# A change to a kernel

A Trainium2 kernel in raw Bass. Each change is traced through the code before it is run; then its result is given, and at the end why.

## The inputs

From the reference program:

~~~python
kernel_name = 'mk_sandwich_d1_jaxref_r4_c83c6a'
~~~

The reference program's inputs, by name, type and shape:

~~~text
L0_attn_x: float32 [1, 4096, 512]
L0_attn_A_log: float32 [512, 16]
L0_attn_D_skip: float32 [512]
L0_attn_W_x: float32 [512, 96]
L0_attn_W_dt: float32 [64, 512]
L0_attn_b_dt: float32 [512]
L0_ffn_gate_w: float32 [512, 8]
L0_ffn_w1: float32 [8, 512, 2048]
L0_ffn_b1: float32 [8, 2048]
L0_ffn_w2: float32 [8, 2048, 512]
L0_ffn_b2: float32 [8, 512]
L0_ffn_wd: float32 [8, 512, 32]
L0_ffn_wu: float32 [8, 32, 512]
L0_ffn_sw1: float32 [512, 2048]
L0_ffn_sb1: float32 [2048]
L0_ffn_sw2: float32 [2048, 512]
L0_ffn_sb2: float32 [512]
L0_ffn_swd: float32 [512, 32]
L0_ffn_swu: float32 [32, 512]
~~~

## The kernel

This version passes the check below. Parts that the changes do not touch are left out, as marked.

~~~python
from contextlib import ExitStack
import concourse.bass as bass
from concourse import mybir
F32 = mybir.dt.float32
F32R = mybir.dt.float32r
I32 = mybir.dt.int32
ALU = mybir.AluOpType
ACT = mybir.ActivationFunctionType
AXX = mybir.AxisListType.X
P = 128
T, D = 4096, 512
NS, RANK = 16, 64
DT = D // P
CH = 512
CT = CH // P
NCH = T // CH
NT = T // P
E, K = 8, 2
CAP = int(T * 1.25 / E)
SLOTS = K * CAP
FF, LR = 4 * D, 32
FC = FF // P
# ... lines 23 to 26 left out
def after(eng, sem, value):
    if isinstance(value, int) and value <= 0:
        return
    eng.wait_ge(sem, value)
# ... lines 31 to 33 left out
def prepare(nc, sem, const, early, x, A_log, D_skip, W_x, W_dt, b_dt, dt_d, dtx_d, bc_d, xT_d):
    ident, A_neg, eps, Dg = const["ident"], const["A_neg"], const["eps"], const["Dg"]
    NX = RANK + 2 * NS
    XR = 3
    with ExitStack() as ctx:
        def sb(name, shape, dt=F32):
            return ctx.enter_context(nc.sbuf_tensor(name, shape, dt))
# ... lines 41 to 46 left out
        half = sb("a_minus_half", [P, CT])
# ... lines 48 to 51 left out
        u, w1, low, lg = (sb(n, [P, DT, CH]) for n in ("a_u", "a_w1", "a_low", "a_lg"))
        dt, dx = ring("a_dt", 2, [P, DT, CH]), ring("a_dx", 2, [P, DT, CH])
        psT = [ctx.enter_context(nc.psum_tensor(f"a_psT{q}", [P, CH], F32)) for q in range(2)]
        psX = ctx.enter_context(nc.psum_tensor("a_psX", [P, CH], F32))
        psZ = ctx.enter_context(nc.psum_tensor("a_psZ", [P, DT, CH], F32))
# ... lines 57 to 65 left out
        s_az, s_u, s_w1, s_lg, s_low, s_r, s_dt, s_dx = (
# ... lines 67 to 70 left out
        def steps(lead, lag):
            return range(-lead, NCH + lag)
        @block.sync
        def _(sp):
# ... lines 75 to 122 left out
        def _(pool):
# ... lines 124 to 142 left out
        def _(act):
# ... lines 144 to 190 left out
        def _(dve):
# ... lines 192 to 239 left out
        def _(pe):
            def turn(c):
                pe.wait_ge(s_xn, (c + 1) * CT)
                for d in range(DT):
                    after(pe, s_xnT, c * DT + d - 1)
                    for t in range(CT):
                        last = nc.tensor.transpose(psT[d % 2][:, t * P:(t + 1) * P],
                                                   xn[c % XR][:, t, d * P:(d + 1) * P], ident[:, :])
                    last.then_inc(s_xT, 1)
            def step_size(c):
                pe.wait_ge(s_xpT, c + 1)
                after(pe, s_r, c)
                for d in range(DT):
                    last = nc.tensor.matmul(psZ[:, d, :], wdt[:, d * P:(d + 1) * P], xpT[c % 2][:, :],
                                            start=True, stop=True)
                last.then_inc(s_z, 1)
            def project(c):
                after(pe, s_xpT, c)
                for d in range(DT):
                    pe.wait_ge(s_xnT, c * DT + d + 1)
                    last = nc.tensor.matmul(psX[0:NX, :], wx[:, d, :], xnT[c % XR][:, d, :],
                                            start=(d == 0), stop=(d == DT - 1))
                last.then_inc(s_xp, 1)
# ... lines 263 to 283 left out
NU = NS * DT
U_RING, PR_RING = 6, 5
U_LEAD = 5
J = FC + 1
BT = 4
FB = T // (BT * P) - 1
# ... lines 290 to 306 left out
def mix(nc, sem, const, early, x, dt_d, dtx_d, bc_d, xT_d, w, ws_d, lgT_d, x1_d, xt_d, sh_d):
    ident, A_neg, mv1, Dg = const["ident"], const["A_neg"], const["mv_x1"], const["Dg"]
# ... lines 309 to 311 left out
    with ExitStack() as ctx:
        def sb(name, shape, dt=F32):
            return ctx.enter_context(nc.sbuf_tensor(name, shape, dt))
# ... lines 315 to 329 left out
        carry, b1T = few[:, 0:NU], few[:, NU:NU + FC]
# ... lines 331 to 333 left out
        sd, rstd, nmr, sd2, rstd2, nmr2, half = (
            few[:, NU + FC + (14 + i) * CT:NU + FC + (15 + i) * CT] for i in range(7))
        psA = [ctx.enter_context(nc.psum_tensor(f"b_psA{q}", [P, CH], F32)) for q in range(2)]
        psY = ctx.enter_context(nc.psum_tensor("b_psY", [P, CT, P], F32))
        psH = ctx.enter_context(nc.psum_tensor("b_psH", [P, CH], F32))
        psS = [ctx.enter_context(nc.psum_tensor(f"b_psS{t}", [P, D], F32)) for t in range(BT)]
        s_c0, s_half = sem("b_carry_zero"), sem("b_minus_half")
        s_dA, s_u, s_h, s_cd, s_pd, s_y, s_yc = (
            sem(f"b_{n}") for n in ("dA", "u", "h", "carry", "hC", "y_added", "pass_added"))
        s_ys, s_st, s_mv, s_sd, s_rs, s_nm, s_yn, s_st2, s_mv1, s_sd2, s_rs2, s_nm2 = (
# ... lines 344 to 349 stand in the diff
        s_xn, s_T, s_xhi, s_xlo = (sem(f"b_{n}") for n in ("x_normed", "x_turned", "x_hi", "x_lo"))
        s_xt = [sem(f"b_xt_stored{q}") for q in range(2)]
        s_w1 = [sem(f"b_w1_loaded{k}") for k in range(W1_RING)]
        s_w2 = [sem(f"b_w2_loaded{k}") for k in range(W2_RING)]
        s_mm1, s_ev, s_g, s_h0a, s_h0, s_hh, s_hl, s_mm2, s_yev = (
# ... lines 355 to 361 left out
        s_whs, s_wls = ([sem(f"b_w_{n}_stored{q}") for q in range(2)] for n in ("hi", "lo"))
# ... lines 363 to 391 left out
        def _(sp):
# ... lines 393 to 482 left out
        def _(act):
# ... lines 484 to 554 left out
            def split_hi(i):
# ... lines 556 to 558 left out
                nc.scalar.copy(halves(hh, i), raw_pair(i)).then_inc(s_wh, 1)
            def static_hi():
                act.wait_ge(s_stat, 5 * 16)
                nc.scalar.copy(L1h[:, :, 0:L3].rearrange("p a (g n) -> p a g n", g=3),
                               wd_raw.unsqueeze(2).to_broadcast([P, DT, 3, LR])).then_inc(s_lhi, 1)
                nc.scalar.copy(L1h[:, :, L3:L3 + E], gate_raw).then_inc(s_lhi, 1)
                nc.scalar.copy(L2[:, :], wu_raw).then_inc(s_lhi, 1)
            for g in range(END):
# ... lines 567 to 571 left out
                if g == NU:
                    act.wait_ge(s_bias, 32)
                    nc.scalar.mul(b2bc[:, :], b2bc[:, :], SHARE).then_inc(s_b02, 1)
# ... lines 575 to 602 left out
        def _(dve):
            nc.vector.memset(carry[:, :], 0.0).then_inc(s_c0, 1)
            dve.wait_ge(s_c0, 1)
            def recur(g):
# ... lines 607 to 611 left out
                nc.vector.tensor_tensor_scan(psA[q][:, :], psA[q][:, :], u[g % U_RING][:, :],
                                             carry[:, k:k + 1], ALU.mult, ALU.add).then_inc(s_h, 1)
# ... lines 614 to 634 left out
            def x_lo(b, t):
                dve.wait_ge(s_xhi, b * BT + t + 1)
                cols = slice(t * P, (t + 1) * P)
                nc.vector.tensor_tensor(Xl[:, :, cols], psH[:, :].rearrange("p (a b) -> p a b", a=DT),
                                        Xh[:, :, cols].bitcast(F32), ALU.subtract).then_inc(s_xlo, 1)
            def low_rank_lo(b):
                dve.wait_ge(s_h0a, b + 1)
                third = slice(2 * LR, L3)
# ... lines 643 to 649 stand in the diff
                    dve.wait_ge(s_T, min(b + 2, FB + 1) * BT)
                    dve.wait_ge(s_xt[t - 2], min(b + 2, FB + 1) * (BT // 2) * 16)
                nc.vector.scalar_tensor_tensor(yst[t][:, :], psS[t][:, :], SHARE, b2bc[:, :], ALU.mult, ALU.add)\
                    .then_inc(s_yev, 1)
            def static_lo():
                dve.wait_ge(s_stat, 5 * 16)
                dve.wait_ge(s_lhi, 3)
                nc.vector.tensor_tensor(L1l[:, :, 0:L3].rearrange("p a (g n) -> p a g n", g=3),
                                        wd_raw.unsqueeze(2).to_broadcast([P, DT, 3, LR]),
                                        L1h[:, :, 0:L3].rearrange("p a (g n) -> p a g n", g=3).bitcast(F32),
                                        ALU.subtract).then_inc(s_llo, 1)
                nc.vector.tensor_tensor(L1l[:, :, L3:L3 + E], gate_raw, L1h[:, :, L3:L3 + E].bitcast(F32),
                                        ALU.subtract).then_inc(s_llo, 1)
                nc.vector.tensor_tensor(L2[LR:2 * LR, :], wu_raw[LR:2 * LR, :], L2[LR:2 * LR, :].bitcast(F32),
                                        ALU.subtract).then_inc(s_l2, 1)
# ... lines 665 to 690 left out
        def _(pool):
# ... lines 692 to 700 left out
            def h_lo(b, j):
# ... lines 702 to 706 left out
                nc.gpsimd.tensor_tensor(hl[:, o, :], hb[:, k, :], hh[:, o, :].bitcast(F32),
                                        ALU.subtract).then_inc(s_hl, 1)
            def inverse(c):
# ... lines 710 to 712 left out
                nc.gpsimd.tensor_scalar(nmr[:, :], mv[:, :, 0], -1.0, None, ALU.mult).then_inc(s_neg, 1)
                pool.wait_ge(s_sd, c + 1)
                nc.gpsimd.tensor_tensor(rstd[:, :], sd[:, :], half[:, :], ALU.pow).then_inc(s_rs, 1)
                pool.wait_ge(s_neg, c + 1)
                pool.wait_ge(s_rs, c + 1)
                nc.gpsimd.tensor_tensor(nmr[:, :], nmr[:, :], rstd[:, :], ALU.mult).then_inc(s_nm, 1)
# ... lines 719 to 723 left out
            def inverse_x1(b):
# ... lines 725 to 728 left out
                nc.gpsimd.tensor_scalar(nmr2[:, :], mv1[:, rows, 0], -1.0, None, ALU.mult).then_inc(s_neg2, 1)
                pool.wait_ge(s_sd2, b + 1)
                nc.gpsimd.tensor_tensor(rstd2[:, :], sd2[:, :], half[:, :], ALU.pow).then_inc(s_rs2, 1)
                pool.wait_ge(s_neg2, b + 1)
                pool.wait_ge(s_rs2, b + 1)
                nc.gpsimd.tensor_tensor(nmr2[:, :], nmr2[:, :], rstd2[:, :], ALU.mult).then_inc(s_nm2, 1)
# ... lines 735 to 759 left out
            def load_first():
# ... lines 761 to 763 left out
                for part, a in enumerate(const["weights"]["W1"]):
                    nc.gpsimd.dma_start(a[:, 0:AHEAD, :, :].rearrange("p j a f -> p j (a f)"),
                                        ws_d[0:AHEAD, :, part, :].rearrange("j p x -> p j x")).then_inc(s_first, 16)
            nc.gpsimd.memset(half[:, :], -0.5).then_inc(s_half, 1)
# ... lines 768 to 796 left out
        def _(pe):
            def add(g):
# ... lines 799 to 802 left out
                for t in range(CT):
                    last = nc.tensor.matmul(psY[:, t, :], pr[g % PR_RING][:, t * P:(t + 1) * P], ident[:, :],
                                            start=(n == 0 and t == 0), stop=False, is_transpose=True,
                                            skip_group_check=True)
                last.then_inc(s_y, 1)
            def add_skip(s):
                pe.wait_ge(s_sk, (s + 1) * 16)
                for t in range(CT):
                    last = nc.tensor.matmul(psY[:, t, :], sk[:, t * P:(t + 1) * P], Dg[:, s % DT, :],
                                            start=False, stop=True, skip_group_check=True)
                last.then_inc(s_yc, 1)
            def turn(b, t):
# ... lines 815 to 819 left out
                for d in range(DT):
                    last = nc.tensor.transpose(psH[:, d * P:(d + 1) * P], xn[t % 2][:, d * P:(d + 1) * P], ident[:, :])
                last.then_inc(s_T, 1)
            def up(b, j):
# ... lines 824 to 834 left out
                for d in range(DT):
                    for i, (a, v) in enumerate(((wh, Xh), (wh, Xl), (wl, Xh))):
                        last = nc.tensor.matmul(out, a[:, d, :], v[:, d, :],
                                                start=(d == 0 and i == 0), stop=(d == DT - 1 and i == 2))
                last.then_inc(s_mm1, 1)
            def down(b, j):
                if j == 0:
                    after(pe, s_yev, b * BT)
                    pe.wait_ge(s_h0, b + 1)
                    for t in range(BT):
                        last = nc.tensor.matmul(psS[t][:, :], hh0[:, t * P:(t + 1) * P], L2[:, :], start=True, stop=False)
                else:
# ... lines 847 to 849 left out
                    w2h, w2l = w2[n % W2_RING][:, 0, :], w2[n % W2_RING][:, 1, :]
                    for t in range(BT):
                        cols = slice(t * P, (t + 1) * P)
# ... lines 853 to 859 stand in the diff
                    if g % NS == NS - 1:
                        add_skip(g // NS)
# ... lines 862 to 873 left out
SB = T // (BT * P)
ST = SLOTS // P
# ... lines 876 to 879 left out
RING = 4
FRONT, FRONT_0 = (2, 6, 10, 14), (15, 16)
BATCH = 8
BATCHES = K * NT // BATCH
BATCH_AT = (6, 7, 8, 9, 10, 11, 12, 12)
PICKED = 4 + 6 * K
TRAIL = 2
REST_AT = (1, 3)
# ... lines 888 to 899 left out
def expert_weights(nc):
    spent, whole = ExitStack(), ExitStack()
    def sb(name, shape, dt, where):
        return where.enter_context(nc.sbuf_tensor(name, shape, dt))
# ... lines 904 to 911 left out
def experts(nc, sem, const, w, ws_d, lgT_d, x1_d, xt_d, acc_d, w_d, out_d):
    ident, eps, mv1 = const["ident"], const["eps"], const["mv_x1"]
    wgt = const["wgt"]
    with ExitStack() as ctx:
        def sb(name, shape, dt=F32, where=ctx):
            return where.enter_context(nc.sbuf_tensor(name, shape, dt))
# ... lines 918 to 931 left out
        raw = [sb(f"raw{q}", [P, 512]) for q in range(RING)]
# ... lines 933 to 938 left out
        RB = sb("RB", [P, K, NT, E], F32, rt)
        U, ones = sb("U", [P, P], F32, rt), sb("ones", [P, P], F32, rt)
        lg = sb("lg", [P, NT, E], F32, rt)
        m8, r8, w8 = sb("m8", [P, NT], F32, rt), sb("r8", [P, NT], F32, rt), sb("w8", [P, E], F32, rt)
        mx, pos = sb("mx", [P, K, NT], F32, rt), sb("pos", [P, K, NT], F32, rt)
        tok, tok_f = sb("tok", [P, NT], I32, rt), sb("tok_f", [P, NT], F32, rt)
# ... lines 945 to 947 left out
        high1 = sb("high_one_hot", [P, 2, BATCH, E * ST], F32R, rt)
        count_i = RA[:, :, :, :].rearrange("p k t e -> p (k t e)").bitcast(I32)[:, 0:P]
        weight_rows = ones[0:K * NT, :]
        late = RB[:, 1, :, :].rearrange("p t e -> p (t e)").bitcast(I32)
# ... lines 952 to 964 left out
        b1T, b1e = biases[:, 0:(E + 1) * FC], biases[:, (E + 1) * FC:(E + 2) * FC]
# ... lines 966 to 972 left out
        half = mv1[:, 0, :]
# ... lines 974 to 978 left out
        psH = [ctx.enter_context(nc.psum_tensor(f"c_psH{q}", [P, 512], F32)) for q in range(2)]
        psT = [ctx.enter_context(nc.psum_tensor(f"c_psT{q}", [P, DT, P], F32)) for q in range(2)]
        psY = [ctx.enter_context(nc.psum_tensor(f"c_psY{t}", [P, D], F32)) for t in range(BT)]
# ... lines 982 to 987 left out
        s_spare, s_slots, s_sidx, s_share = (
            sem(f"c_{n}") for n in ("spare_rows", "slot_rows", "scatter_rows", "share"))
        s_whi, s_wlo = sem("c_weights_hi"), sem("c_weights_lo")
        s_bin, s_bt, s_b1, s_b2 = (sem(f"c_{n}") for n in ("b1_in", "b1_turned", "b1", "b2"))
        s_T, s_xhi, s_xlo = (sem(f"c_{n}") for n in ("turned", "x_hi", "x_lo"))
        s_mm1, s_gelu, s_hhi, s_hlo, s_mm2, s_yev = (
            sem(f"c_{n}") for n in ("hidden", "gelu", "h_hi", "h_lo", "mm2", "y_out"))
        s_lin, s_lT, s_lg = (sem(f"c_{n}") for n in ("logits_in", "logits_turned", "logits"))
        s_rc, s_v, s_ex, s_cum, s_rows, s_low, s_high, s_add, s_idx = (
            sem(f"c_{n}") for n in ("router_consts", "router_step", "router_exp", "cumulated",
                                    "rows", "low_one_hot", "high_one_hot", "slots_added", "expert_slots"))
        s_heq = sem("c_high_equal")
        s_cf, s_st = sem("c_counts"), sem("c_slot_tokens")
        s_b1e = sem("c_b1_expert")
        g_sp, g_pool, g_pe, g_act, g_dve = (sem(f"c_gate_{n}") for n in ("sp", "pool", "pe", "act", "dve"))
# ... lines 1003 to 1013 left out
        def unit(g=None, m=None):
            i = g if m is None else PAIRS + m
            return i, TG2 if m is None else 1
        def tiles_before(i):
            return i * TG2 if i <= PAIRS else PAIRS * TG2 + i - PAIRS
        def last_y(m):
            return yst[Y_TILE[1][m]] if m < BT else sums_of[m]
# ... lines 1021 to 1026 stand in the diff
            o, n = EB[k]
            return dict(B=e * 3 + 1 + k, t0=e * ST + BT + o, x0=e * ST + o, n=n, gathered=True, e=e, k=k)
        X_OF = (2, 0, 1)
        def piece(wset, w_):
            W1, W2, WD, WU = wset
            r = raw[w_ % RING]
            if w_ < 2:
                a = slice(2 * w_, 2 * w_ + 2)
                v = r[:, 0:2 * LR].rearrange("p (a n) -> p a n", a=2)
                hi, lo = (m[:, a, 0:L3].rearrange("p a (g n) -> p a g n", g=3) for m in (L1h, L1l))
                return (WD.rearrange("(a p) n -> p a n", p=P)[:, a, :], v, hi, lo,
                        v.unsqueeze(2).to_broadcast([P, 2, 3, LR]))
            if w_ < 4:
                a = slice((w_ - 2) * 256, (w_ - 1) * 256)
                return WU[:, a], r[0:L3, 0:256], L2[:, a], L2[0:LR, a], r[0:L3, 0:256]
            j = (w_ - 4) // 2
            if w_ % 2 == 0:
                v = r[:, :].rearrange("p (a n) -> p a n", a=DT)
                return (W1.rearrange("(a p) f -> p a f", p=P)[:, :, j * P:(j + 1) * P], v,
                        W1h[:, j, :, :], W1l[:, j, :, :], v)
            return W2[j * P:(j + 1) * P, :], r[:, :], W2h[:, j, :], W2l[:, j, :], r[:, :]
        def group_of(j):
            return [j in k for k in GROUPS].index(True)
        def pieces_of(j):
            return range(0, 4) if j == 0 else range(2 + 2 * j, 4 + 2 * j)
        def weights_of(e):
            def at(a):
                return a[bass.ds(e, 1), :, :].rearrange("o r c -> (o r) c")
            return at(w["w1"]), at(w["w2"]), at(w["wd"]), at(w["wu"])
        def first_piece(s):
            return (s - 1) * PIECES
        def first_round(s):
            return (s - 1) * (PIECES // RING)
        SHARED_W = (w["sw1"], w["sw2"], w["swd"], w["swu"])
# ... lines 1061 to 1068 left out
        def step_after(k, pair, row):
            steps = {}
# ... lines 1071 to 1079 left out
        def _(sp):
            def load_chunk(s, wset, j):
                for w_ in pieces_of(j):
                    pass_gate(sp, s_wlo, first_piece(s) + w_ - RING + 1, g_sp)
                    src, view = piece(wset, w_)[:2]
                    if w_ in (2, 3):
                        for g in range(2):
                            sp.dma_start(view[g * LR:(g + 1) * LR, :], src).then_inc(s_raw[w_ % RING], 16)
                        view = view[2 * LR:L3, :]
                    sp.dma_start(view, src).then_inc(s_raw[w_ % RING], 16)
            def load_pieces(s, wset):
                for j in range(J):
                    load_chunk(s, wset, j)
            def bias2(e, at):
                pass_gate(sp, s_b2w, at["t0"], g_sp)
                sp.dma_start(b2bc[:, :], w["b2"][bass.ds(e, 1), :].rearrange("o d -> (o d)").partition_broadcast(P))\
                    .then_inc(s_b2, 16)
            sp.dma_start(raw[0][:, 0:P], w["b1"].rearrange("e (c p) -> (e c) p", p=P)).then_inc(s_bin, 16)
            sp.dma_start(raw[1][0:FC, 0:P], w["sb1"].rearrange("(c p) -> c p", p=P)).then_inc(s_bin, 16)
# ... lines 1099 to 1105 stand in the diff
                load_pieces(e + 1, weights_of(e))
                bias2(e, expert(e, 0))
            def load_pair(g):
# ... lines 1109 to 1116 left out
            sp.wait_ge(s_wlo, first_piece(E) + PIECES)
            sp.wait_ge(s_mm1, (expert(E - 1, 0)["B"] + 1) * J)
# ... lines 1119 to 1122 left out
            for g in range(PAIRS):
# ... lines 1124 to 1127 left out
                if g == 5:
                    sp.wait_ge(s_mm1, (expert(E - 1, 1)["B"] + 1) * J)
# ... lines 1130 to 1135 left out
        def _(act):
            def convert(s, w_, used=None):
                _, _, hi, _, view = piece(SHARED_W, w_)
                act.wait_ge(s_raw[w_ % RING],
                            (first_round(s) + w_ // RING + 1 + 2 * s * (w_ % RING > 1)) * 16)
                if used is not None:
                    act.wait_ge(s_mm2, used)
                nc.scalar.copy(hi, view).then_inc(s_whi, 1)
# ... lines 1144 to 1146 left out
            def x_hi(at, xb, used, t):
                act.wait_ge(s_T, at["x0"] + t + 1)
                if used is not None:
                    after(act, s_mm1, used)
                nc.scalar.copy(X[xb][0][:, :, t * P:(t + 1) * P], psT[t % 2][:, :, :]).then_inc(s_xhi, 1)
            def weigh_bias(at, t):
# ... lines 1153 to 1162 left out
                nc.scalar.mul(out, b2bc[:, :], scale).then_inc(s_b2w, 1)
# ... lines 1164 to 1175 left out
            def run(at, b1, nxt=None, wset=None, rest=None, extra=None, weigh=True, front=FRONT):
                G, n = at["B"] * J, at["n"]
                for j in range(J):
                    act.wait_ge(s_mm1, G + j + 1)
                    after(act, s_hlo, G + j)
                    if j == 0:
                        nc.scalar.activation(h32[0:L3, 0:n * P], psH[0][0:L3, 0:n * P], ACT.Gelu).then_inc(s_gelu, 1)
                    else:
                        nc.scalar.activation(h32[:, 0:n * P], psH[j % 2][:, 0:n * P], ACT.Gelu,
# ... lines 1185 to 1205 stand in the diff
                nc.scalar.activation(lg[:, :, :], lg[:, :, :], ACT.Exp).then_inc(s_ex, 1)
            def store_weights():
                act.wait_ge(s_wT, 1)
                nc.scalar.copy(weight_rows, psT[1][0:K * NT, 0, :]).then_inc(s_wTc, 1)
                act.wait_ge(s_wTc, 1)
# ... lines 1211 to 1217 stand in the diff
                pass_gate(act, s_gelu, expert(e, 0)["B"] * J, g_act)
                nc.scalar.copy(b1e[:, :], b1T[:, bass.ds(e * FC, FC)]).then_inc(s_b1e, 1)
                act.wait_ge(s_b1e, e + 1)
                run(expert(e, 0), b1e, nxt=nxt(e, 1), rest=(e + 1, expert(e - 1, 2) if e else shared(SB - 1)))
                run(expert(e, 1), b1e, nxt=nxt(e, 2), extra=step_after(1, norm_pair, norm_rows) if last else None)
                if last:
                    run(expert(e, 2), b1e, extra=step_after(2, norm_pair, norm_rows), weigh=False)
                else:
                    run(expert(e, 2), b1e, nxt=nxt(e + 1, 0), wset=e + 2)
            for e in range(E - 1):
                expert_blocks(e)
            expert_blocks(E - 1, last=True)
            nc.scalar.activation(sd[:, 0, 1:2], eps, ACT.Sqrt)
            for m in range(BT, LASTS):
                i, _ = unit(m=m)
                act.wait_ge(d_mv, tiles_before(i) + 1)
                nc.scalar.activation(sd[:, i % 4, 0:1], mv[:, i % 4, 0:1, 1], ACT.Sqrt, bias=eps).then_inc(d_sd, 1)
# ... lines 1235 to 1247 stand in the diff
                nc.gpsimd.indirect_dma_start(
                    out=xrow[t % 2][:, :], out_offset=None, in_=xt_d[:, :],
                    in_offset=bass.IndirectOffsetOnAxis(ap=idx[:, EB[k][0] + t:EB[k][0] + t + 1], axis=0),
# ... lines 1251 to 1270 left out
            def scatter(e, k):
                at = expert(e, k)
# ... lines 1273 to 1284 left out
            def load_shared(k):
                a, n = GROUPS[k][0] - 1, len(GROUPS[k])
                for part, (m1, m2) in enumerate(((W1h, W2h), (W1l, W2l))):
                    if k >= AHEAD:
                        nc.gpsimd.dma_start(m1[:, a:a + n, :, :].rearrange("p j a f -> p j (a f)"),
                                            ws_d[a:a + n, :, part, :].rearrange("j p x -> p j x")).then_inc(s_pre[k], 16)
# ... lines 1291 to 1299 left out
            nc.gpsimd.iota(tok[:, :], [[P, NT]], base=1, channel_multiplier=1).then_inc(s_rc, 1)
# ... lines 1301 to 1306 left out
            nc.gpsimd.tensor_copy(tok_f[:, :], tok[:, :]).then_inc(s_cf, 1)
            nc.gpsimd.tensor_copy(count_f[:, :], count_i).then_inc(s_cf, 1)
            nc.gpsimd.affine_select(out=U[:, :], in_=U[:, :], compare_op=ALU.is_gt, fill=0.0,
                                    base=0, pattern=[[1, P]], channel_multiplier=-1).then_inc(s_rc, 1)
# ... lines 1311 to 1328 stand in the diff
                gathers(e, 2, range(2))
                scatter(e, 0)
                gathers(e, 2, range(2, 4))
                gather_weights(e, 2)
                slots_known(e + 1)
# ... lines 1334 to 1345 stand in the diff
                q = i % 4
                pool.wait_ge(d_mv, tiles_before(i) + n)
                after(pool, d_n, tiles_before(i - 3) if i >= 4 else 0)
                nc.gpsimd.tensor_scalar(sd[:, q, 0:n], mv[:, q, 0:n, 1], EPS, None, ALU.add).then_inc(d_sd, 1)
                nc.gpsimd.tensor_scalar(nm[:, q, 0:n], mv[:, q, 0:n, 0], -1.0, None, ALU.mult).then_inc(d_neg, 1)
                pool.wait_ge(d_sd, i + 1)
                nc.gpsimd.tensor_tensor(rs[:, q, 0:n], sd[:, q, 0:n], half[:, 0:n], ALU.pow).then_inc(d_rs, 1)
                pool.wait_ge(d_neg, i + 1)
                pool.wait_ge(d_rs, i + 1)
                nc.gpsimd.tensor_tensor(nm[:, q, 0:n], nm[:, q, 0:n], rs[:, q, 0:n], ALU.mult).then_inc(d_nm, 1)
            def gather_last(m):
                col = EB[1][0] + m
                pool.wait_ge(s_mm1, expert(E - 1, 2)["B"] * J + m + 2)
# ... lines 1359 to 1376 left out
            nc.gpsimd.memset(half[:, :], -0.5).then_inc(d_half, 1)
# ... lines 1378 to 1397 left out
        def _(dve):
            def x_lo(at, xb, t):
                dve.wait_ge(s_xhi, at["x0"] + t + 1)
                cols = slice(t * P, (t + 1) * P)
                nc.vector.tensor_tensor(X[xb][1][:, :, cols], psT[t % 2][:, :, :], X[xb][0][:, :, cols].bitcast(F32),
                                        ALU.subtract).then_inc(s_xlo, 1)
            def leave(at, t):
                dve.wait_ge(s_mm2, (at["B"] + 1) * J)
# ... lines 1406 to 1412 stand in the diff
                    after(dve, s_mm2, G + j - 1 if j >= 2 else G)
                    dve.wait_ge(s_gelu, G + j + 1)
                    if j == 0:
                        two, third = ((slice(*r), a[1]) for r in ((0, 2 * LR), (2 * LR, L3)))
                        nc.vector.tensor_copy(hh[0][two], h32[two])
                        nc.vector.tensor_copy(hl[0][third], h32[third]).then_inc(s_hhi, 1)
                        dve.wait_ge(s_hhi, G + 1)
                        nc.vector.tensor_tensor(hh[0][third], h32[third], hl[0][third].bitcast(F32), ALU.subtract)\
                            .then_inc(s_hlo, 1)
                    else:
                        nc.vector.tensor_copy(hh[j % 2][a], h32[a]).then_inc(s_hhi, 1)
                        dve.wait_ge(s_hhi, G + j + 1)
                        nc.vector.tensor_tensor(hl[j % 2][a], h32[a], hh[j % 2][a].bitcast(F32), ALU.subtract)\
                            .then_inc(s_hlo, 1)
                    if late is not None and j == 0:
                        for t in (2, 3):
                            leave(late, t)
                    if nxt and j - 1 in front and front.index(j - 1) < nxt[0]["n"]:
                        x_lo(*nxt, front.index(j - 1))
# ... lines 1432 to 1437 stand in the diff
                    for t in range(2):
                        leave(at, t)
# ... lines 1440 to 1444 left out
            def over_e(a):
                return a.unsqueeze(2).to_broadcast([P, NT, E])
# ... lines 1447 to 1453 stand in the diff
            def probabilities():
                dve.wait_ge(s_ex, 1)
                step(v.tensor_reduce(m8[:, :], lg[:, :, :], AXX, ALU.add))
                step(v.reciprocal(r8[:, :], m8[:, :]))
                step(v.tensor_tensor(lg[:, :, :], lg[:, :, :], over_e(r8[:, :]), ALU.mult))
            def pick(k):
                step(v.tensor_reduce(wgt[:, k, :], lg[:, :, :], AXX, ALU.max))
                step(v.tensor_tensor(RB[:, k, :, :], lg[:, :, :], over_e(wgt[:, k, :]), ALU.is_equal))
                step(v.tensor_tensor(RB[:, k, :, :], RB[:, k, :, :], w8b, ALU.mult))
                step(v.tensor_reduce(mx[:, k, :], RB[:, k, :, :], AXX, ALU.max))
            def mark(k):
                step(v.tensor_tensor(OH[:, k, :, :], RB[:, k, :, :], over_e(mx[:, k, :]), ALU.is_equal))
                if k + 1 < K:
                    step(v.scalar_tensor_tensor(lg[:, :, :], OH[:, k, :, :], -2.0, lg[:, :, :], ALU.mult, ALU.add))
                else:
                    assert count[0] == PICKED
# ... lines 1470 to 1500 left out
            def expert_slots(e):
# ... lines 1502 to 1504 left out
                v.tensor_copy(idx[:, :], slot_g[:, bass.ds(e * ST, ST)]).then_inc(s_idx, 1)
            def scatter_rows(e):
                for i in range(4):
                    pass_gate(dve, s_yst[i], added(e, i), g_dve)
                v.tensor_copy(sidx[:, :], slot_s[:, bass.ds(e * ST, ST)]).then_inc(s_sidx, 1)
            def one_hots(i):
                k, r = i * BATCH // NT, slice(i * BATCH % NT, i * BATCH % NT + BATCH)
                low, high = low1[:, i % 2, :, :], high1[:, i % 2, :, :]
                def spread(a, n):
                    return a.unsqueeze(2).to_broadcast([P, BATCH, n])
                def counts(n):
                    return count_f[:, 0:n].unsqueeze(1).to_broadcast([P, BATCH, n])
                dve.wait_ge(s_rows, 1)
# ... lines 1518 to 1525 stand in the diff
                dve.wait_ge(s_st, 1)
                v.tensor_scalar(slot_g[:, :], slot_s[:, :], -1.0, 0.0, ALU.add, ALU.max).then_inc(s_st, 1)
# ... lines 1528 to 1531 left out
                dve.wait_ge(s_slots, 1)
                v.scalar_tensor_tensor(spare[:, :], slot_s[:, :], 0.0, spare[:, :], ALU.is_equal, ALU.mult).then_inc(s_slots, 1)
# ... lines 1534 to 1550 stand in the diff
                for t in range(n):
                    v.bn_stats(st[:, i % 2, t, :], tile_of(t)).then_inc(d_st, 1)
                for t in range(n):
# ... lines 1554 to 1584 left out
            def leave_rows(m):
                dve.wait_ge(d_done, m - BT + 1)
                dve.wait_ge(d_fill, m + 1)
                v.scalar_tensor_tensor(sums_of[m][:, :], psY[m - BT][:, :], scale_of(m), sums_of[m][:, :],
                                       ALU.mult, ALU.add).then_inc(d_fill, 1)
                dve.wait_ge(d_fill, LASTS + m - BT + 1)
            def scale_rows(m):
                i, _ = unit(m=m)
# ... lines 1593 to 1598 left out
            def steps_of(k):
                steps = step_after(k, add_pair, add_rows)
                for g, (at_k, j) in enumerate(PAIR_AT):
                    if at_k == k:
                        steps.setdefault(j, []).append(lambda g=g: stats_pair(g))
                if k == 2:
                    for m, j in enumerate(ROW_AT):
                        steps.setdefault(j, []).append(lambda m=m: sum_rows(m))
                    for o, j in enumerate(FILL_AT):
# ... lines 1608 to 1619 stand in the diff
            run(expert(e, 2), late=expert(e, 1), extra=steps_of(2), leaves=False)
            for m in range(BT, LASTS + 2):
                if m < LASTS:
# ... lines 1623 to 1629 left out
        def _(pe):
            def turn(at, t):
                pe.wait_ge(s_xg[t % 2], (at["x0"] // 2 + t // 2 + 1) * 16)
                after(pe, s_xlo, at["x0"] + t - 1)
                for d in range(DT):
                    last = nc.tensor.transpose(psT[t % 2][:, d, :], xrow[t % 2][:, d * P:(d + 1) * P], ident[:, :])
                last.then_inc(s_T, 1)
            def products(out, pairs):
                n = 3 * len(pairs)
                i = 0
                for (ah, al), (bh, bl) in pairs:
                    for a, b in ((ah, bh), (ah, bl), (al, bh)):
                        last = nc.tensor.matmul(out, a, b, start=(i == 0), stop=(i == n - 1))
                        i += 1
                return last
            def run(at, xb, s, lead=None, nxt=None, extra=None, final=False, front=FRONT):
# ... lines 1646 to 1648 left out
                def up(j):
# ... lines 1650 to 1652 left out
                    else:
                        pe.wait_ge(s_wlo, first_piece(s) + (4 if j == 0 else 4 + 2 * j))
                    after(pe, s_gelu, G + j - 1 if j >= 2 else G)
                    if j == 0:
                        if at["gathered"]:
                            pe.wait_ge(s_xlo, at["x0"] + n)
                        wh, wl = L1h, L1l
                    else:
                        wh, wl = W1h[:, j - 1, :, :], W1l[:, j - 1, :, :]
                    out = psH[j % 2][0:L3 + E if j == 0 else P, cols]
# ... lines 1663 to 1671 stand in the diff
                    for t in range(n):
                        c = slice(t * P, (t + 1) * P)
                        if j == 0:
                            if at["gathered"]:
                                pe.wait_ge(s_yev, at["t0"] - (2 if at["k"] == 1 else 4) + min(t, 1 if at["k"] == 1 else 3) + 1)
                            last = nc.tensor.matmul(psY[t][:, :], hh[0][0:L3, c], L2[:, :], start=True, stop=False)
                            continue
                        wh, wl = W2h[:, j - 1, :], W2l[:, j - 1, :]
                        for i, (a, b) in enumerate(((hh, wh), (hh, wl), (hl, wh))):
                            last = nc.tensor.matmul(psY[t][:, :], a[j % 2][:, c], b,
                                                    start=False, stop=(j == J - 1 and i == 2))
                        if final and j == J - 1 and t < n - 1:
                            last.then_inc(d_done, 1)
                    last.then_inc(d_done if final and j == J - 1 else s_mm2, 1)
# ... lines 1686 to 1688 left out
                for j in range(J):
                    if j + 1 < J:
                        up(j + 1)
                    if nxt and j in front and front.index(j) < nxt["n"]:
                        t = front.index(j)
                        turn(nxt, t)
                    if extra and j in extra:
                        for part in extra[j]:
                            part()
# ... lines 1698 to 1713 stand in the diff
                pe.wait_ge(s_b1, 2)
                picked = OH[:, :, :, :].rearrange(flat)
                nc.tensor.matmul(psT[0][:, :, :].rearrange("p a b -> p (a b)"), U[:, :], picked, start=True, stop=True)
                nc.tensor.matmul(psT[1][:, :, :].rearrange("p a b -> p (a b)"), ones[:, :], picked,
                                 start=True, stop=True).then_inc(s_cum, 1)
            def turn_weights():
                pe.wait_ge(s_rows, 1)
                nc.tensor.transpose(psT[1][0:K * NT, 0, :], wgt[:, :, :].rearrange("p k t -> p (k t)"), ident[:, :])\
                    .then_inc(s_wT, 1)
            def add_slots(i):
                pe.wait_ge(s_low, i + 1)
                pe.wait_ge(s_high, i + 1)
                for o in range(BATCH):
                    last = nc.tensor.matmul(psT[0][:, 0, 0:E * ST], low1[:, i % 2, o, :], high1[:, i % 2, o, :],
                                            start=(i == 0 and o == 0), stop=(i == BATCHES - 1 and o == BATCH - 1))
                last.then_inc(s_add, 1)
            steps = {0: [turn_logits], 3: [cumulate], 6: [turn_weights], FRONT_0[0] - 1: [lambda: pe.wait_ge(s_wTc, 1)]}
# ... lines 1731 to 1744 left out
def program(nc, a, out):
    with ExitStack() as ctx:
        def sem(name):
            return ctx.enter_context(nc.semaphore(name))
# ... lines 1749 to 1755 left out
        const = {n: ctx.enter_context(nc.sbuf_tensor(n, s, d)) for n, s, d in (
            ("ident", [P, P], F32), ("eps_row", [P, LINE], F32), ("mv_x1", [P, NT, 2], F32))}
        const["eps"] = const["eps_row"][:, 0:1]
        const["wgt"] = ctx.enter_context(nc.sbuf_tensor("wgt", [P, K, NT], F32))
        const["A_neg"] = const["wgt"][:, :, :].rearrange("p k t -> p (k t)").rearrange("p (a n) -> p a n", a=DT)
        const["weights"] = expert_weights(nc)
        with ExitStack() as scans:
            def tile(name, shape):
                return scans.enter_context(nc.sbuf_tensor(name, shape, F32))
# ... lines 1765 to 1770 left out
            def sem_kept(name):
                kept.append(nc.alloc_semaphore(name=name))
                return kept[-1]
            def sem_of_phase(name):
                own.append(nc.alloc_semaphore(name=name))
# ... lines 1776 to 1784 left out
            def kept_tile(name, shape, dt=F32R, where=ctx):
                return where.enter_context(nc.sbuf_tensor(name, shape, dt, side="right"))
# ... lines 1787 to 1814 left out
~~~

## The check

Each version is built for the chip and then run in the instruction-level simulator with its race detector on. The run must end, and the outputs must be finite and agree with the reference within bounds. A version can fail by a data race, a semaphore race, a deadlock, NaN or inf, wrong values, a read of memory that it has not written, or a refusal by the build. The simulator fills memory that was never written with NaN and refuses most reads of bytes that still belong to an earlier tile. The race detector takes semaphore waits and drains, with what follows from them, as order. Queue order serves between TensorE's matmuls and transposes, except in the row-tile case below; on another engine it does not order a compute instruction's write after an earlier compute instruction's read, whatever the distance. It also counts as data races, when nothing orders them, two engines on one PSUM bank and 32-partition quadrant, reads included; two matmuls from different row tiles of one tiling mode into one bank and quadrant; and two Pool instructions in which different Q7 cores both read or both write the same 16 partitions, the cores being counted from each operand's start partition. A wait on an engine's compute instruction covers its earlier compute instructions. Most reads of SBUF or PSUM bytes last written under another tensor's name are refused, padding included.

## Change 1, to the kernel above

~~~diff
--- before.py
+++ after.py
@@ -344,6 +344,7 @@
             sem(f"b_{n}") for n in ("y_out", "stats", "meanvar", "var_eps", "rstd", "nmr", "normed", "stats2",
                                     "meanvar_x1", "var_eps2", "rstd2", "nmr2"))
         s_x1 = [sem(f"b_x1_{q}") for q in range(2)]
+        s_tile = sem("b_last_tiles")
         s_first = sem("b_first_weights_in")
         s_neg, s_neg2 = sem("b_minus_mean"), sem("b_minus_mean2")
         s_out = sem("b_x1_stored")
@@ -643,7 +644,10 @@
                 nc.vector.tensor_tensor(hh0[third, :], g0[third, :], hh0[third, :].bitcast(F32), ALU.subtract)\
                     .then_inc(s_h0, 1)
             def shared_out(b, t):
-                dve.wait_ge(s_mm2, (b + 1) * J)
+                if b < FB - 1:
+                    dve.wait_ge(s_mm2, (b + 1) * J)
+                else:
+                    dve.wait_ge(s_tile, t + 1)
                 dve.wait_ge(s_b02, 1)
                 after(dve, s_sh[t], b * 16)
                 if t >= 2:
@@ -853,7 +857,9 @@
                         hi, lo = hh[:, n % HH_RING, cols], hl[:, n % HH_RING, cols]
                         for i, (a, v) in enumerate(((hi, w2h), (hi, w2l), (lo, w2h))):
                             last = nc.tensor.matmul(psS[t][:, :], a, v, start=False, stop=(j == FC and i == 2))
-                last.then_inc(s_mm2, 1)
+                        if b == FB - 1 and j == FC and t < BT - 1:
+                            last.then_inc(s_tile, 1)
+                last.then_inc(s_tile if b == FB - 1 and j == FC else s_mm2, 1)
             for g in range(END):
                 if g < UNITS:
                     add(g)
@@ -1021,6 +1027,10 @@
         def logits_in(b):
             a = (OH if b < 4 else RB)[:, :, :, :].rearrange("p k t e -> p (k t e)")
             return a[b % 4 * 32:b % 4 * 32 + E, :]
+        def logits_out(b):
+            return psT[b % 2][:, :, :].rearrange("p a b -> p (a b)")
+        def logit_column(b):
+            return 2 * P + (b % 4 // 2 * 2 + b // 4) * BT * E
         def shared(b):
             return dict(B=0, t0=0, n=BT, gathered=False, k=2)
         def expert(e, k):
@@ -1099,7 +1109,7 @@
             for b in range(SB):
                 sp.dma_start(logits_in(b), lgT_d[:, b * BT * P:(b + 1) * BT * P]).then_inc(s_lin, 16)
             sp.dma_start(b2bc[:, :], w["sb2"].partition_broadcast(P)).then_inc(s_b2, 16)
-            sp.wait_ge(s_bt, 2)
+            sp.wait_ge(s_bt, 1)
             load_pieces(1, weights_of(0))
             bias2(0, expert(0, 0))
             for e in range(1, E):
@@ -1185,21 +1195,20 @@
                                              bias=b1[:, j - 1:j]).then_inc(s_gelu, 1)
                     if nxt and j - 1 in front and front.index(j - 1) < nxt[0]["n"]:
                         x_hi(*nxt, front.index(j - 1))
-                    if extra and j in extra:
-                        for part in extra[j]:
-                            part()
                     if weigh and j in WEIGH_AT and WEIGH_AT.index(j) < n:
                         weigh_bias(at, WEIGH_AT.index(j))
                     if wset is not None and j >= TRAIL:
                         convert_chunk(wset, j - TRAIL, at)
                     if rest is not None and j in REST_AT:
                         convert_chunk(rest[0], J - TRAIL + REST_AT.index(j), rest[1])
+                    if extra and j in extra:
+                        for part in extra[j]:
+                            part()
                 if nxt and J - 1 in front:
                     x_hi(*nxt, front.index(J - 1))
             act.wait_ge(s_bt, 1)
             nc.scalar.copy(b1T[:, 0:E * FC], psT[0][:, 0, 0:E * FC]).then_inc(s_b1, 1)
-            act.wait_ge(s_bt, 2)
-            nc.scalar.copy(b1T[:, E * FC:], psT[1][:, 0, 0:FC]).then_inc(s_b1, 1)
+            nc.scalar.copy(b1T[:, E * FC:], psT[0][:, 1, 0:FC]).then_inc(s_b1, 1)
             act.wait_ge(s_b1, 2)
             def exponentials():
                 act.wait_ge(s_v, 2)
@@ -1211,7 +1220,17 @@
                 for k in range(K):
                     act.dma_start(w_d[k].rearrange("(r p) o -> r (p o)", p=P), weight_rows[k * NT:(k + 1) * NT, :])\
                         .then_inc(s_wst, 16)
-            run(shared(SB - 1), b1T[:, E * FC:], nxt=(expert(0, 0), X_OF[0], None), front=FRONT_0, wset=1, extra={1: (exponentials,), 8: (store_weights,)})
+            def weigh_one_hots(i):
+                act.wait_ge(s_heq, i + 1)
+                for o in range(BATCH):
+                    t = i * BATCH % NT + o
+                    high = high1[:, i % 2, o, :]
+                    last = nc.scalar.mul(high, high.bitcast(F32), tok_f[:, t:t + 1])
+                last.then_inc(s_high, 1)
+            steps = {1: [exponentials], 7: [store_weights]}
+            for i, j in enumerate(BATCH_AT):
+                steps.setdefault(j, []).append(lambda i=i: weigh_one_hots(i))
+            run(shared(SB - 1), b1T[:, E * FC:], nxt=(expert(0, 0), X_OF[0], None), front=FRONT_0, wset=1, extra=steps)
             def expert_blocks(e, last=False):
                 def nxt(e_, k):
                     return (expert(e_, k), X_OF[k], (expert(e_, k)["B"] - 2) * J + 1)
@@ -1235,13 +1254,6 @@
                 norm_rows(m)
         @block.gpsimd
         def _(pool):
-            def lows(s, j):
-                for w_ in pieces_of(j):
-                    _, _, hi, lo, view = piece(SHARED_W, w_)
-                    if w_ in (2, 3):
-                        hi, view = lo, view[0:LR, :]
-                    pool.wait_ge(s_whi, first_piece(s) + w_ + 1)
-                    nc.gpsimd.tensor_tensor(lo, view, hi.bitcast(F32), ALU.subtract).then_inc(s_wlo, 1)
             def gather(e, k, t):
                 at = expert(e, k)
                 pass_gate(pool, s_T, at["x0"] + t - 1, g_pool)
@@ -1311,18 +1323,12 @@
             nc.gpsimd.memset(fresh.rearrange("p (x t) -> p x t", t=NT)[:, :, 0:1], 0.0).then_inc(s_rc, 1)
             for k in range(2, len(GROUPS)):
                 load_shared(k)
-            for j in range(J - 6):
-                lows(1, j)
             slots_known(0)
             gathers(0, 0, range(2))
             pool.wait_ge(s_wst, K * 16)
             gather_weights(0, 0)
-            for j in range(J - 6, J - TRAIL):
-                lows(1, j)
             gathers(0, 1, range(2))
             store_shared(SB - 1)
-            for j in range(J - TRAIL, J):
-                lows(1, j)
             gathers(0, 1, range(2, 4))
             gather_weights(0, 1)
             def steady(e):
@@ -1334,12 +1340,8 @@
                 gathers(e + 1, 0, range(2))
                 gather_weights(e + 1, 0)
                 scatter(e, 1)
-                for j in range(J - TRAIL):
-                    lows(e + 2, j)
                 gathers(e + 1, 1, range(2))
                 scatter(e, 2)
-                for j in range(J - TRAIL, J):
-                    lows(e + 2, j)
                 gathers(e + 1, 1, range(2, 4))
                 gather_weights(e + 1, 1)
             def inverse(i, n):
@@ -1406,7 +1408,14 @@
                 dve.wait_ge(s_b2w, at["t0"] + t + 1)
                 out, scale = y_out(at, t)
                 nc.vector.scalar_tensor_tensor(out, psY[t][:, :], scale, out, ALU.mult, ALU.add).then_inc(s_yev, 1)
-            def run(at, nxt=None, extra=None, late=None, leaves=True, front=FRONT):
+            def lows(s, j):
+                for w_ in pieces_of(j):
+                    _, _, hi, lo, view = piece(SHARED_W, w_)
+                    if w_ in (2, 3):
+                        hi, view = lo, view[0:LR, :]
+                    dve.wait_ge(s_whi, first_piece(s) + w_ + 1)
+                    nc.vector.tensor_tensor(lo, view, hi.bitcast(F32), ALU.subtract).then_inc(s_wlo, 1)
+            def run(at, nxt=None, wset=None, rest=None, extra=None, late=None, leaves=True, front=FRONT):
                 G, n = at["B"] * J, at["n"]
                 for j in range(J):
                     a = (slice(0, P), slice(0, n * P))
@@ -1432,6 +1441,10 @@
                     if extra and j in extra:
                         for part in extra[j]:
                             part()
+                    if wset is not None and j >= TRAIL:
+                        lows(wset, j - TRAIL)
+                    if rest is not None and j in REST_AT:
+                        lows(rest, J - TRAIL + REST_AT.index(j))
                 if nxt and J - 1 in front:
                     x_lo(*nxt, front.index(J - 1))
                 if leaves:
@@ -1447,7 +1460,7 @@
             v = nc.vector
             w8b = w8[:, :].unsqueeze(1).to_broadcast([P, NT, E])
             def less_max():
-                dve.wait_ge(s_lg, 4)
+                dve.wait_ge(s_lg, SB)
                 dve.wait_ge(s_rc, 7 + E)
                 step(v.tensor_reduce(m8[:, :], lg[:, :, :], AXX, ALU.max))
                 step(v.tensor_tensor(lg[:, :, :], lg[:, :, :], over_e(m8[:, :]), ALU.subtract))
@@ -1518,8 +1531,6 @@
                 after(dve, s_add, i - 1)
                 v.tensor_tensor(high, counts(E * ST), spread(hl_f[:, 0, k, r], E * ST), ALU.is_equal).then_inc(s_heq, 1)
                 v.tensor_tensor(low, counts(P), spread(hl_f[:, 1, k, r], P), ALU.is_equal).then_inc(s_low, 1)
-                dve.wait_ge(s_heq, i + 1)
-                v.tensor_tensor(high, high.bitcast(F32), spread(tok_f[:, r], E * ST), ALU.mult).then_inc(s_high, 1)
             def find_slots():
                 dve.wait_ge(s_add, BATCHES)
                 v.tensor_copy(slot_s[:, :], psT[0][:, 0, 0:E * ST]).then_inc(s_st, 1)
@@ -1534,17 +1545,18 @@
                 dve.wait_ge(s_slots, 2)
                 v.scalar_tensor_tensor(slot_s[:, :], slot_s[:, :], -1.0, spare[:, :], ALU.add, ALU.add).then_inc(s_slots, 1)
                 dve.wait_ge(s_slots, 3)
-            dve.wait_ge(s_lT, 1)
-            for q in range(4):
-                nc.vector.tensor_copy(lg[:, :, :].rearrange("p (i q t) e -> p q i (t e)", q=4, t=BT)[:, q, :, :],
-                                      psY[q][:, 0:SB // 4 * BT * E].rearrange("p (i x) -> p i x", i=SB // 4))\
-                    .then_inc(s_lg, 1)
-            routing = {0: [less_max], 1: [probabilities, lambda: pick(0), lambda: mark(0)],
+            def logits():
+                dve.wait_ge(s_lT, 2)
+                for b in range(SB):
+                    o = logit_column(b)
+                    v.tensor_copy(lg[:, b * BT:(b + 1) * BT, :].rearrange("p t e -> p (t e)"),
+                                  logits_out(b)[:, o:o + BT * E]).then_inc(s_lg, 1)
+            routing = {0: [logits, less_max], 1: [probabilities, lambda: pick(0), lambda: mark(0)],
                        2: [lambda: pick(1), lambda: mark(1)], 3: [totals, sums], 4: [places], 5: [table_rows]}
             for i, j in enumerate(BATCH_AT):
                 routing.setdefault(j, []).append(lambda i=i: one_hots(i))
             routing[BATCH_AT[-1] + 1] = [find_slots]
-            run(shared(SB - 1), nxt=(expert(0, 0), X_OF[0]), front=FRONT_0, extra=routing)
+            run(shared(SB - 1), nxt=(expert(0, 0), X_OF[0]), front=FRONT_0, wset=1, extra=routing)
             def stats(i, n, tile_of):
                 q = i % 4
                 after(dve, d_nm, i - 3)
@@ -1608,12 +1620,13 @@
                         steps.setdefault(j, []).append(lambda o=o: fill_rows(BT + o))
                 return steps
             def first_block(e):
-                run(expert(e, 0), late=expert(e - 1, 2), nxt=(expert(e, 1), X_OF[1]), extra={12: (lambda: scatter_rows(e),)})
+                run(expert(e, 0), late=expert(e - 1, 2), nxt=(expert(e, 1), X_OF[1]), rest=e + 1,
+                    extra={12: (lambda: scatter_rows(e),)})
             for e in range(E - 1):
                 first_block(e)
                 run(expert(e, 1), nxt=(expert(e, 2), X_OF[2]))
                 expert_slots(e + 1)
-                run(expert(e, 2), late=expert(e, 1), nxt=(expert(e + 1, 0), X_OF[0]))
+                run(expert(e, 2), late=expert(e, 1), nxt=(expert(e + 1, 0), X_OF[0]), wset=e + 2)
             e = E - 1
             first_block(e)
             run(expert(e, 1), nxt=(expert(e, 2), X_OF[2]), extra=steps_of(1))
@@ -1663,9 +1676,6 @@
                     products(out, [((wh[:, d, :], wl[:, d, :]), (Xh[:, d, cols], Xl[:, d, cols]))
                                    for d in range(DT)]).then_inc(s_mm1, 1)
                 def down(j):
-                    if j == 0:
-                        if lead:
-                            pe.wait_ge(s_lg, 4)
                     pe.wait_ge(s_hlo, G + j + 1)
                     if s == 0 and 0 < j <= AHEAD:
                         pe.wait_ge(s_pre[group_of(j)], 32)
@@ -1698,16 +1708,20 @@
                     down(j)
             def turn_biases():
                 pe.wait_ge(s_bin, 32)
-                nc.tensor.transpose(psT[0][:, 0, :], raw[0][:, 0:P], ident[:, :]).then_inc(s_bt, 1)
-                nc.tensor.transpose(psT[1][:, 0, 0:FC], raw[1][0:FC, 0:P], ident[0:FC, 0:FC]).then_inc(s_bt, 1)
+                nc.tensor.transpose(psT[0][:, 0, :], raw[0][:, 0:P], ident[:, :])
+                nc.tensor.transpose(psT[0][:, 1, 0:FC], raw[1][0:FC, 0:P], ident[0:FC, 0:FC]).then_inc(s_bt, 1)
             def turn_logits():
                 pe.wait_ge(s_lin, SB * 16)
-                for t in range(NT):
-                    b = t // BT
-                    k, o = b % 4 * 32, (b // 4 * BT + t % BT) * E
-                    last = nc.tensor.transpose(psY[b % 4][:, o:o + E], logits_in(b)[:, t % BT * P:(t % BT + 1) * P],
-                                               ident[k:k + E, k:k + E])
-                last.then_inc(s_lT, 1)
+                pe.wait_ge(s_b1, 2)
+                for half in range(2):
+                    after(pe, s_lT, half)
+                    for t in range(NT):
+                        b, o = t // BT, logit_column(t // BT) + t % BT * E
+                        if b % 4 // 2 == half:
+                            k = b % 4 * 32
+                            last = nc.tensor.transpose(logits_out(b)[:, o:o + E],
+                                                       logits_in(b)[:, t % BT * P:(t % BT + 1) * P], ident[k:k + E, k:k + E])
+                    last.then_inc(s_lT, 1)
             def cumulate():
                 pe.wait_ge(s_v, PICKED)
                 pe.wait_ge(s_rc, 7 + E)
~~~

### Trace

1. Hunks in order.
 - mix: new semaphore `s_tile`; `shared_out` of the last block waits on it; `down` increments it per row tile of psS in place of the last `s_mm2`.
 - experts helpers: `logits_out` and `logit_column` put the router logits into psT.
 - SP: waits `s_bt` 1 instead of 2.
 - ACT `run`: `extra` moves behind weigh and convert. The second bias copy reads psT[0][:, 1, 0:FC].
 - ACT: `weigh_one_hots` takes over the token multiply; `store_weights` moves from j=8 to j=7.
 - Pool: `lows` and its calls removed. DVE: `lows` added, with `wset`/`rest`.
 - DVE: `logits` becomes eight copies waiting `s_lT` 2; `less_max` waits `s_lg` SB=8; the multiply goes from `one_hots`.
 - PE: no `s_lg` wait in `down(0)`; biases both in psT[0]; logits in two halves.

2. `s_tile`. FB = 4096/512 - 1 = 7, so the last block is b=6, and J=17. For b=6, j=16 the loop increments after t=0, 1, 2 and the line after the loop increments for t=3, so the values are 1 to 4. `shared_out(6, t)` waits t+1. Matmuls finish in program order, so t+1 means that psS[t] is complete. The four psS are [P, 512] fp32, one 2 KiB bank each, so DVE on psS[0] beside PE on psS[1] shares no bank.

3. Does anything need the lost increment? `s_mm2` now ends at 7*17-1 = 118. The only printed reader of `(b + 1) * J` for b=6 was `shared_out` itself, and it has moved. Ring waits for hh, hl and w2 are left out; a ring reuse looks backward and would not need the final value, though those lines are not visible. The yst tiles: in blocks 0 to 5 they are written while the pipeline goes on, and t >= 2 keeps its waits on `s_T` and `s_xt`.

4. Logit columns. psT[q] is [P, 4, 128], viewed as 512 columns. `logit_column`: b=0 gives 256, b=4 gives 288, b=2 gives 320, b=6 gives 352, each 32 wide, all in psT[0]; b=1, 5, 3, 7 have the same columns in psT[1]. The end is 384. Biases take columns 0 to 143 of psT[0]. Nothing overlaps.

5. Row tiles in one bank: b%4 sets the input partitions 0, 32, 64, 96, hence the row tile. psT[0] now gets row tile 0 (b=0, 4) and row tile 64 (b=2, 6). Can they be in flight together? `after(pe, s_lT, half)` with half=1 waits for 1, and the increment is on the last transpose of half 0 (b=5). A wait on it covers the earlier ones, b=0 and b=4 included. Within half 0, psT[0] sees only tile 0 and psT[1] only tile 32; half 1 has 64 and 96. That conflict is closed.

6. The two bias transposes share psT[0] without a wait: one has K=128, the other K=16 from partition 0. The race concerns different row tiles of one tiling mode; a 128-row and a 32-row tile are two modes, and the columns are disjoint. They issue in order, and `s_bt` 1 on the second covers both, so SP may overwrite raw[0] and raw[1] and ACT may read both column ranges. The first logit transpose waits `s_b1` 2, so PE writes psT[0] only after ACT has left that bank. ACT needs only `s_bt` for these copies, so no cycle.

7. Reading logits. `logits` waits `s_lT` 2, so both banks are quiet. The eight copies write lg rows b*4 to b*4+3, and `less_max` waits 8. PE next writes psT in `cumulate`, behind `s_v` PICKED = 16, which follows the copies. `logits` does not use `step`, so the `s_v` counts stand. The dropped `s_lg` wait in `down(0)` protected psY, which no longer holds logits. The loop name `half` is local to `turn_logits`.

8. `weigh_one_hots(i)`: t = i*8 % 32 + o matches the old `r`. The product of a 0/1 mask and a token is the same value as before. The `[P, 1]` operand is a legal ACT scale. Who orders tok_f for ACT? Pool copies tok_f, then count_f. DVE reads count_f before `s_heq`, so whatever wait covers count_f covers the earlier tok_f copy, and `act.wait_ge(s_heq, i + 1)` carries it over. The wait line for count_f itself is left out.

9. Reuse of high1[:, i % 2]: DVE waits `s_add` >= i-1, so batch i-2 was multiplied by PE, which had waited `s_high` i-1 from ACT. For i=7 that is `s_add` 6. `s_high` gets one increment per batch on the eighth multiply, so the counts fit `i + 1`.

10. Deadlock among ACT, DVE, PE at j=12. ACT does gelu(12), convert chunk 10, then weigh 6 and 7. Chunk 10 is pieces 22, 23; the loader needs `s_wlo` >= 20, chunk 8, which is lowered by DVE at j=10. DVE's batch 6 and 7 at j=12 need `s_add` 5 and 6, whose ACT parts sit at j=10 and j=11. `hlo` is issued before `extra`, so PE's `down(12)` is free. The exact trip of `add_slots` is left out, but at 12 or 13 the gelu and hlo results that the PE needs are issued ahead of these extras. No cycle appears. At j=7 `store_weights` waits for `turn_weights` at PE j=6, which is earlier.

11. `lows` on DVE. First trip: j=2 does chunk 0, four pieces, against ACT's convert at j=2; DVE's waits `s_whi` 1 to 4. Middle: j=9, chunk 7, pieces 16, 17. Last: j=16, chunk 14. Chunks 15 and 16 come at j=1, 3 of `expert(e, 0)` with `rest=e + 1`, as on ACT, e=7 included; `wset=e + 2` matches ACT's. Chunk 16 (pieces 34, 35) loads after `s_wlo` 32, chunk 14, so SP's `bias2` is not held by chunk 15 or 16.

12. Overwriting `lo` tiles: `s_whi` follows an ACT copy that waited `s_mm2`, so PE has finished with the old weights. Operands start at partition 0 in both inputs, L2[0:LR] in place included, and `static_lo` already runs the same 4-D form on DVE. The Pool waits that vanish were only on `s_whi`; gathers keep `pass_gate` on `s_T`, and `s_wst` stays before `gather_weights(0, 0)`.

13. ACT's `extra` order in the last expert: `extra`, which holds the norms, now stands after weigh in `run`. Weigh needs yst release by stores; no printed wait makes that depend on the following norm, but the Pool tail is partly left out.

14. Weighing: the riskiest new access is the logit transposes of two row tiles into one psT bank, closed by `after(pe, s_lT, half)`. Remaining doubt lies in unseen waits on `s_mm2`, `s_bt` or `s_lT`. The forecast is that the version passes.

Verdict before the run: it passes the check (chance of passing: 83 in 100).

### Result

The version passed the check. It also gave the right result on a Trainium2 chip.

## Why change 1 passed

A near version failed with a data race:

~~~text
PsumBankConflict: PSUM bank conflict (core 0): PE WRITE(c_psT1) and the earlier PE WRITE(c_psT1) both use PSUM bank 3, partitions 0-31, and nothing orders them: the earlier instruction is PE instruction #5338 and engine PE is only synchronized with PE instructions through #5308. PSUM collision: two Tensor Engine matmuls from different row tiles (stationary operands at SBUF partitions 0 and 32, tiling mode 32x128) write the same PSUM bank quadrant (partitions 0-127 and 0-127) without ordering. The PE array runs different row tiles of one tiling mode concurrently; on trn2 this is NRT error 1004 (PSUM_COLLISION) at 4 or more fp32 columns per matmul and silently wrong sums at 1-2 columns.
[cut]
~~~

From that version to this one (the hunks that bear on the fault; 2 others are left out):

~~~diff
--- before.py
+++ after.py
@@ -1028,4 +1028,8 @@
             a = (OH if b < 4 else RB)[:, :, :, :].rearrange("p k t e -> p (k t e)")
             return a[b % 4 * 32:b % 4 * 32 + E, :]
+        def logits_out(b):
+            return psT[b % 2][:, :, :].rearrange("p a b -> p (a b)")
+        def logit_column(b):
+            return 2 * P + (b % 4 // 2 * 2 + b // 4) * BT * E
         def shared(b):
             return dict(B=0, t0=0, n=BT, gathered=False, k=2)
@@ -1205,6 +1209,5 @@
             act.wait_ge(s_bt, 1)
             nc.scalar.copy(b1T[:, 0:E * FC], psT[0][:, 0, 0:E * FC]).then_inc(s_b1, 1)
-            act.wait_ge(s_bt, 2)
-            nc.scalar.copy(b1T[:, E * FC:], psT[1][:, 0, 0:FC]).then_inc(s_b1, 1)
+            nc.scalar.copy(b1T[:, E * FC:], psT[0][:, 1, 0:FC]).then_inc(s_b1, 1)
             act.wait_ge(s_b1, 2)
             def exponentials():
@@ -1544,7 +1547,9 @@
                 dve.wait_ge(s_slots, 3)
             def logits():
-                dve.wait_ge(s_lT, 1)
-                v.tensor_copy(lg[:, :, :].rearrange("p t e -> p (t e)"),
-                              psT[1][:, :, :].rearrange("p a b -> p (a b)")[:, P:P + NT * E]).then_inc(s_lg, 1)
+                dve.wait_ge(s_lT, 2)
+                for b in range(SB):
+                    o = logit_column(b)
+                    v.tensor_copy(lg[:, b * BT:(b + 1) * BT, :].rearrange("p t e -> p (t e)"),
+                                  logits_out(b)[:, o:o + BT * E]).then_inc(s_lg, 1)
             routing = {0: [logits, less_max], 1: [probabilities, lambda: pick(0), lambda: mark(0)],
                        2: [lambda: pick(1), lambda: mark(1)], 3: [totals, sums], 4: [places], 5: [table_rows]}
@@ -1704,15 +1709,18 @@
             def turn_biases():
                 pe.wait_ge(s_bin, 32)
-                nc.tensor.transpose(psT[0][:, 0, :], raw[0][:, 0:P], ident[:, :]).then_inc(s_bt, 1)
-                nc.tensor.transpose(psT[1][:, 0, 0:FC], raw[1][0:FC, 0:P], ident[0:FC, 0:FC]).then_inc(s_bt, 1)
-            logits_out = psT[1][:, :, :].rearrange("p a b -> p (a b)")
+                nc.tensor.transpose(psT[0][:, 0, :], raw[0][:, 0:P], ident[:, :])
+                nc.tensor.transpose(psT[0][:, 1, 0:FC], raw[1][0:FC, 0:P], ident[0:FC, 0:FC]).then_inc(s_bt, 1)
             def turn_logits():
                 pe.wait_ge(s_lin, SB * 16)
-                for t in range(NT):
-                    b = t // BT
-                    k, o = b % 4 * 32, P + t * E
-                    last = nc.tensor.transpose(logits_out[:, o:o + E], logits_in(b)[:, t % BT * P:(t % BT + 1) * P],
-                                               ident[k:k + E, k:k + E])
-                last.then_inc(s_lT, 1)
+                pe.wait_ge(s_b1, 2)
+                for half in range(2):
+                    after(pe, s_lT, half)
+                    for t in range(NT):
+                        b, o = t // BT, logit_column(t // BT) + t % BT * E
+                        if b % 4 // 2 == half:
+                            k = b % 4 * 32
+                            last = nc.tensor.transpose(logits_out(b)[:, o:o + E],
+                                                       logits_in(b)[:, t % BT * P:(t % BT + 1) * P], ident[k:k + E, k:k + E])
+                    last.then_inc(s_lT, 1)
             def cumulate():
                 pe.wait_ge(s_v, PICKED)
~~~

The place most likely to break is `turn_logits`. The operands of `logits_in(b)` start at partition `b % 4 * 32`, so the eight blocks use four row tiles, and their outputs now share the two psT banks. The message states the rule, as does the Trainium skill's PSUM page: two matmuls from different row tiles of one tiling mode must not write one bank and quadrant unordered; queue order does not serve there.

The near version sent all 32 transposes into `psT[1]`, with no wait between them. Its run stopped on two PE writes to c_psT1, stationary operands at partitions 0 and 32, mode 32x128; likely a transpose of b=0 and one of b=1, as the message names no source line.

Here `psT[b % 2]` puts tiles 0 and 32 in different banks. What remains is 0 with 64 in psT[0] and 32 with 96 in psT[1]. Those pairs fall in different halves, and `after(pe, s_lT, half)` makes half 1 wait for the increment on the last transpose of half 0, which covers the earlier ones. The near version also put the 16-row bias transpose in psT[1]; here both biases lie in psT[0], and `pe.wait_ge(s_b1, 2)` puts ACT's reads of them, hence both transposes, before the first logit.

The trace in hindsight. Step 5 decided it: half 0 holds tiles 0 and 32 in separate banks, half 1 holds 64 and 96, with a wait between. Step 6 closes the bias transposes partly by two tiling modes; between biases and logits the `s_b1` wait it quotes is what orders them. Recounted: 118 for `s_mm2`, columns 256 to 383, eight `s_lg` copies, chunk 10 as pieces 22 and 23 with `s_wlo` at 20. Steps 3, 8, 10 and 13 rested on left-out lines: other `s_mm2` waits, the count_f wait, the trip of `add_slots`, the Pool tail. The pass settles these for the simulator, and the correct chip result is reported too.

To carry over. When TensorE outputs are moved into fewer PSUM banks, list each matmul's operand start partition, and check that different row tiles of one tiling mode sharing a bank and quadrant have between them a wait that covers the earlier one, or an explicit drain.
